# A change to a kernel

A Trainium2 kernel in Tile for eight cores. Each change is traced through the code before it is run; then its result is given, and at the end why.

## The inputs

From the reference program:

~~~python
kernel_name = 'mk_metaformer_d1_conv_nhwc256_r4_6ef7ac'
~~~

The reference program's inputs, by name, type and shape, before any split over the cores:

~~~text
x: bfloat16 [4, 48, 48, 64]
L0_conv_W_qkv: bfloat16 [64, 192]
L0_conv_b_qkv: bfloat16 [192]
L0_conv_W_proj: bfloat16 [64, 64]
L0_conv_b_proj: bfloat16 [64]
L0_ffn_router_w: bfloat16 [8, 64]
L0_ffn_w1: bfloat16 [8, 682, 64]
L0_ffn_w2: bfloat16 [8, 64, 682]
L0_ffn_w3: bfloat16 [8, 682, 64]
~~~

## The kernel

This version passes the check below.

~~~python
import numpy as np
import ml_dtypes
import concourse.bass as bass
from concourse import mybir
F32 = mybir.dt.float32
BF = mybir.dt.bfloat16
F16 = mybir.dt.float16
U16 = mybir.dt.uint16
U32 = mybir.dt.uint32
ALU = mybir.AluOpType
ACT = mybir.ActivationFunctionType
AX = mybir.AxisListType
CAP = 168
SORTED = (164, 140, 132, 124, 116, 112, 104, 100)
CAPS = (SORTED,) * 3
OFFS = tuple(tuple(sum(c[:e]) for e in range(9)) for c in CAPS)
HT = 114
NE = 8
CH = (2, 0, 1)
SCALE = 8 ** -0.5
def input_shard_spec():
    return {"x": (("core_a", "core_b"), None, None, None)}
def _consts():
    p = np.arange(128)
    inv = 1.0 / 10000.0 ** (np.arange(2) / 2.0)
    n = np.arange(64)
    d = p % 8
    pos = np.where(d[:, None] < 4, (n // 8)[None, :], (n % 8)[None, :])
    ang = pos * inv[d % 2][:, None]
    f = np.zeros((128, 0), np.float32)
    cols = {}
    def add(store, name, a):
        cols[name] = (store["w"], a.shape[1])
        store["a"].append(a)
        store["w"] += a.shape[1]
    fs = {"a": [], "w": 0}
    add(fs, "cos", np.cos(ang).astype(np.float32))
    add(fs, "sin", np.sin(ang).astype(np.float32))
    h = (p % 64) // 8
    add(fs, "hmask", (h[:, None] == np.arange(8)[None, :]).astype(np.float32))
    for c in range(2):
        add(fs, f"eoff{c}", np.tile(np.array(OFFS[c][1:], np.float32)[None, :], (128, 1)))
    add(fs, "tie", np.tile(np.arange(8, dtype=np.float32)[None, :] / 16, (128, 1)))
    add(fs, "capt", np.tile(np.array(CAPS, np.float32).reshape(1, 24), (128, 1)))
    add(fs, "io8", np.tile(1.0 * np.arange(8, dtype=np.float32)[None, :], (128, 1)))
    add(fs, "qmask", (p[:, None] // 16 == np.arange(8)[None, :]).astype(np.float32))
    add(fs, "mhalf", np.full((128, 4), -0.5, np.float32))
    add(fs, "identf", np.eye(128, dtype=np.float32)[:, 0:9])
    bs = {"a": [], "w": 0}
    add(bs, "ident", np.eye(128))
    add(bs, "tri", 1.0 * (p[:, None] < p[None, :]))
    for c in range(2):
        add(bs, f"eofb{c}", np.tile(1.0 * np.array(OFFS[c][:8])[None, :], (128, 1)))
    reg = np.where(n // 8 < 4, 0, np.where(n // 8 < 6, 1, 2))
    oh = (np.arange(3)[:, None] == reg[None, :]) * 1.0
    r1 = np.zeros((8, 128))
    r1[:3] = np.tile(oh, (1, 2))
    r2 = np.zeros((8, 512))
    r2[:3] = np.tile(-1e30 * (1 - oh), (1, 8))
    ss = {"a": [], "w": 0}
    add(ss, "noh", -np.kron(np.eye(8), np.ones((1, 64))))
    add(ss, "reg1", r1)
    add(ss, "reg2", r2)
    sa = np.concatenate(ss["a"], 1).astype(ml_dtypes.bfloat16)
    fa = np.concatenate(fs["a"], 1).astype(np.float32)
    ba = np.concatenate(bs["a"], 1).astype(ml_dtypes.bfloat16)
    io = (p[:, None] % 16 == p[None, :] % 16).astype(np.float16)
    return fa, ba, sa, io, cols
def kernel(tc, ins, outs):
    nc = tc.nc
    out = outs[0]
    fa, ba, sa, io, cols = _consts()
    sa_d = nc.inline_tensor(sa, "const_small")
    fa_d = nc.inline_tensor(fa, "const_f32")
    ba_d = nc.inline_tensor(ba, "const_bf16")
    io_d = nc.inline_tensor(io, "const_f16")
    import contextlib
    with contextlib.ExitStack() as es:
        cst = es.enter_context(tc.sbuf_pool(name="cst", bufs=1))
        wk = es.enter_context(tc.sbuf_pool(name="wk", bufs=1))
        ps = es.enter_context(tc.psum_pool(name="ps", bufs=1))
        V, A, G, T = nc.vector, nc.scalar, nc.gpsimd, nc.tensor
        SLS = [o[8] for o in OFFS]
        x = ins["x"]
        pid = nc.sync.partition_id()
        hh = pid % 2
        xf = x[0].rearrange("h w c -> (h w) c").rearrange("(t a p) c -> a p t c", a=2, p=128)
        xa = cst.tile([128, 9, 64], BF, name="xa")
        nc.sync.dma_start(out=xa[:, 6:9, :], in_=xf[bass.ds(hh, 1), :, 6:9, :].squeeze(0))
        nc.sync.dma_start(out=xa[:, 0:6, :], in_=xf[bass.ds(hh, 1), :, 0:6, :].squeeze(0))
        ba_s = cst.tile([128, ba.shape[1]], BF, name="ba_s")
        A.dma_start(out=ba_s[:], in_=ba_d[:, :])
        fa_s = cst.tile([128, fa.shape[1]], F32, name="fa_s")
        A.dma_start(out=fa_s[:], in_=fa_d[:, :])
        sa_s = cst.tile([128, sa.shape[1]], BF, name="sa_s")
        V.memset(sa_s[:], 0.0)
        A.dma_start(out=sa_s[0:8, :], in_=sa_d[:, :])
        ones = cst.tile([128, 384], BF, name="ones")
        V.memset(ones[:], 1.0)
        mxa = cst.tile([128, 3, 128], BF, name="mxa")
        V.memset(mxa[:], 0.0)
        def cf(name):
            o, w = cols[name]
            return fa_s[:, o:o + w]
        def cb(name):
            o, w = cols[name]
            return ba_s[:, o:o + w]
        def cs(name, r):
            o, w = cols[name]
            return sa_s[0:r, o:o + w]
        wqkv = cst.tile([65, 192], BF, name="wqkv")
        G.dma_start(out=wqkv[0:64, :], in_=ins["L0_conv_W_qkv"][:, :])
        G.dma_start(out=wqkv[64:65, :], in_=ins["L0_conv_b_qkv"][:].unsqueeze(0))
        wp = cst.tile([65, 64], BF, name="wp")
        G.dma_start(out=wp[0:64, :], in_=ins["L0_conv_W_proj"][:, :])
        G.dma_start(out=wp[64:65, :], in_=ins["L0_conv_b_proj"][:].unsqueeze(0))
        rw = cst.tile([8, 64], BF, name="rw")
        G.dma_start(out=rw[:], in_=ins["L0_ffn_router_w"][:, :])
        io_s = cst.tile([128, 128], F16, name="io_s")
        G.dma_start(out=io_s[:], in_=io_d[:, :])
        xr2 = x[0].rearrange("(r a) w c -> a r (w c)", a=2)
        xres = cst.tile([128, 3, 3, 64], BF, name="xres")
        for i in CH:
            r0 = 8 * i + 2
            segs = [(0, 8, r0)] if i < 2 else [(0, 6, r0), (6, 8, 0)]
            for (a, b, r) in segs:
                nc.sync.dma_start(
                    out=xres[16 * a:16 * b, i].rearrange("p s c -> p (s c)"),
                    in_=xr2[bass.ds(hh, 1), r:r + b - a, :].squeeze(0).rearrange("r (k d) -> r k d", k=16))
        wT, wtail = [], []
        WO = 16
        wTT = cst.tile([128, 2, WO + 2736], BF, name="wTT")
        wS = [cst.tile([128, 2, NE, 343], BF, name=f"wS{c}") for c in range(3)]
        perm = [cst.tile([1, 8], mybir.dt.int32, name=f"perm{c}") for c in range(3)]
        for t_, nm in enumerate(("L0_ffn_w1", "L0_ffn_w3")):
            t = wTT[:, t_:t_ + 1, :]
            u = cst.tile([128, 1, 16], BF, name=f"U{nm}")
            flat = ins[nm][:, :, :].rearrange("e h c -> (e h c)")
            wf = flat[0:2728 * 128].rearrange("(r k) -> r k", k=128) if t_ == 0 else flat[64:64 + 2727 * 128].rearrange("(r k) -> r k", k=128)
            last = 2728 - t_
            V.memset(t[:, 0, WO + 2727:], 0.0)
            V.memset(t[:, 0, WO - 1:WO], 0.0)
            nc.sync.dma_start_transpose(out=t[:, :, WO:WO + 2720], in_=wf[0:2720, :])
            nc.sync.dma_start_transpose(out=u[:], in_=wf[last - 16:last, :])
            wT.append(t)
            wtail.append(u)
        fl3 = ins["L0_ffn_w3"][:, :, :].rearrange("e h c -> (e h c)")
        edge = cst.tile([128, 1], BF, name="edge")
        G.dma_start(out=edge[64:128, :], in_=fl3[0:64].unsqueeze(1))
        G.dma_start(out=edge[0:64, :], in_=fl3[5455 * 64:5456 * 64].unsqueeze(1))
        w2n = cst.tile([128, 4, 684], BF, name="w2n")
        V.memset(w2n[:, :, 682:684], 0.0)
        nc.sync.dma_start(out=w2n[:, :, 0:682], in_=ins["L0_ffn_w2"][:, :, :].rearrange("e c h -> (e c) h").rearrange("(g p) h -> p g h", p=128))
        w2T = cst.tile([HT, 6, NE, 2, 64], BF, name="w2T")
        zz = cst.tile([128, 12 * 128], BF, name="zz")
        xd, xg = [], []
        for c in range(3):
            t = tc.dram_tile([SLS[c], 128], BF, name=f"xd{c}")
            xd.append(t)
            xg.append(cst.tile([128, 1, SLS[c]], BF, name=f"xg{c}"))
        def zero_xd():
            with tc.issue_after(rs_i[-1].ins):
                G.memset(zz[:], 0.0)
            for t, n in zip(xd, SLS):
                a = next(a for a in range(1, 13) if n % a == 0 and n // a <= 128)
                nc.sync.dma_start(out=t[:, :].rearrange("(p a) c -> p (a c)", a=a), in_=zz[0:n // a, 0:a * 128])
        def prep_w(g):
            for hf in range(2):
                tp = ps.tile([HT, 3, 128], BF, name="w2tp", tag="m0")
                for k in range(3):
                    o = 2 * HT * k + hf
                    T.transpose(tp[:, k, :], w2n[:, g, o:o + 2 * HT - 1:2], cb("ident"))
                A.copy(w2T[:, 3 * hf:3 * hf + 3, 2 * g:2 * g + 2, 0], tp[:].rearrange("p q (e c) -> p q e c", e=2))
                V.tensor_copy(w2T[:, 3 * hf:3 * hf + 3, 2 * g:2 * g + 2, 1], w2T[:, 3 * hf:3 * hf + 3, 2 * g:2 * g + 2, 0])
        wr = cst.tile([65, 128], BF, name="wr")
        wv4 = wqkv[:, 0:128].rearrange("p (a b c) -> p a b c", b=2, c=2)
        wr4 = wr[:, :].rearrange("p (a b c) -> p a b c", b=2, c=2)
        V.tensor_scalar(wr4[:, :, 0, :], wv4[:, :, 1, :], -1.0, None, ALU.mult)
        V.tensor_copy(wr4[:, :, 1, :], wv4[:, :, 0, :])
        rwx = cst.tile([9, 64], F32, name="rwx")
        rsum = cst.tile([8, 1], F32, name="rsum")
        rwT = cst.tile([64, 9], F32, name="rwT")
        rhi = cst.tile([65, 9], BF, name="rhi")
        rlo = cst.tile([65, 9], BF, name="rlo")
        wpT = cst.tile([64, 65], F32, name="wpT")
        m2f = cst.tile([65, 9], F32, name="m2f")
        mhi = cst.tile([65, 9], BF, name="mhi")
        mlo = cst.tile([65, 9], BF, name="mlo")
        def prep_router():
            V.memset(rwx[:], -1.0 / 64.0)
            V.tensor_reduce(rsum[:], rw[:], AX.X, ALU.add)
            V.tensor_scalar(rsum[:], rsum[:], -1.0 / 64.0, None, ALU.mult)
            V.tensor_scalar(rwx[0:8, :], rw[:], rsum[:], None, ALU.add)
            rt_ps = ps.tile([64, 9], F32, name="rt_ps", tag="w0")
            T.transpose(rt_ps[:], rwx[:], cf("identf")[0:9, 0:9])
            V.tensor_copy(rwT[:], rt_ps[:])
            V.tensor_copy(rhi[0:64], rwT[:])
            V.tensor_tensor(rlo[0:64], rwT[:], rhi[0:64], ALU.subtract)
            V.memset(rhi[64:65], 0.0)
            V.memset(rlo[64:65], 0.0)
            wpt_ps = ps.tile([64, 66], BF, name="wpt_ps", tag="w0")
            T.transpose(wpt_ps[:, 0:65], wp[:], cb("ident")[0:65, 0:65])
            V.tensor_copy(wpT[:], wpt_ps[:, 0:65])
            m2_ps = ps.tile([65, 9], F32, name="m2_ps", tag="w0")
            T.matmul(m2_ps[:], lhsT=wpT[:], rhs=rwT[:], start=True, stop=True)
            V.tensor_copy(m2f[:], m2_ps[:])
            V.tensor_copy(mhi[:], m2f[:])
            V.tensor_tensor(mlo[:], m2f[:], mhi[:], ALU.subtract)
        xnT, V2, QKbd, atw = [], [], [], []
        for c in range(3):
            t = cst.tile([65, 384], BF, name=f"xnT{c}")
            A.copy(t[64:65, :], ones[64:65, :])
            xnT.append(t)
            t = cst.tile([128, 3, 128], BF, name=f"QKbd{c}")
            V.memset(t[0:64, :, 64:128], 0.0)
            V.memset(t[64:128, :, 0:64], 0.0)
            QKbd.append(t)
        for c in range(3):
            t = cst.tile([128, 3, 2, 4, 2, 9], BF, name=f"V2{c}")
            V.memset(t[:], 0.0)
            V.memset(t[0:64, :, :, :, 0, 8:9], 1.0)
            V.memset(t[64:128, :, :, :, 1, 8:9], 1.0)
            V2.append(t)
            t = cst.tile([65, 384], BF, name=f"atw{c}")
            A.copy(t[64:65, :], ones[64:65, :])
            atw.append(t)
        xrTs = []
        for c in range(3):
            t = cst.tile([65, 384], BF, name=f"xrT{c}")
            A.activation(t[64:65, :], ones[64:65, :], ACT.Copy, scale=0.0)
            xrTs.append(t)
        yT = [cst.tile([128, SLS[c]], BF, name=f"yT{c}") for c in range(3)]
        x2a = cst.tile([128, 3, 3, 64], F32, name="x2a")
        gat = cst.tile([128, 3, 2, 3], F32, name="gat")
        grw = cst.tile([128, 3, 2, 3], F32, name="grw")
        rawsA = cst.tile([128, 3, 3, 9], F32, name="rawsA")
        t8A = cst.tile([128, 3, 3, 8], F32, name="t8A")
        rsA = cst.tile([128, 3, 3], F32, name="rsA")
        idrA = cst.tile([128, 3, 2, 3], F32, name="idrA")
        Ma = cst.tile([128, 3, 3, 8], BF, name="Ma")
        oha = cst.tile([128, 3, 2, 3, 8], F32, name="oha")
        xnda = cst.tile([128, 3, 3, 2, 64], BF, name="xnda")
        wid = cst.tile([128, 3, 24], U16, name="wid")
        mhalf = cf("mhalf")
        last_exp = []
        mt_i = []
        pe_last = []
        rs_i = []
        cnt = [0]
        def rsqrt(ci, dst, ssq, eps):
            v = wk.tile([128, 3], F32, name=f"rsv{ci}")
            V.tensor_scalar(v[:], ssq, 1.0 / 64.0, eps, ALU.mult, ALU.add)
            with tc.high_priority():
                rs_i.append(G.tensor_tensor(dst, v[:], mhalf[:, 0:3], ALU.pow))
        def ytag():
            cnt[0] += 1
            return ("m0", "s2")[cnt[0] % 2]
        def chunk(ci):
            i = CH[ci]
            nt = lambda shape, dt, name: wk.tile(shape, dt, name=f"{name}{ci}")
            pt = lambda shape, dt, name, tag: ps.tile(shape, dt, name=name, tag=f"{tag}{ci}")
            xt = xa[:, 3 * i:3 * i + 3, :]
            s = nt([128, 3], F32, "ln_s")
            V.tensor_reduce(s[:], xt, AX.X, ALU.add)
            xc = nt([128, 3, 64], F32, "ln_xc")
            V.scalar_tensor_tensor(xc[:], s[:].unsqueeze(2).to_broadcast([128, 3, 64]), -1.0 / 64.0, xt, ALU.mult, ALU.add)
            sq = nt([128, 3, 64], F32, "ln_sq")
            V.tensor_tensor(sq[:], xc[:], xc[:], ALU.mult)
            ssq = nt([128, 3], F32, "ln_ssq")
            V.tensor_reduce(ssq[:], sq[:], AX.X, ALU.add)
            rs = nt([128, 3], F32, "ln_rs")
            rsqrt(ci, rs[:], ssq[:], 1e-6)
            xn = nt([128, 3, 64], BF, "xn")
            V.tensor_tensor(xn[:], xc[:], rs[:].unsqueeze(2).to_broadcast([128, 3, 64]), ALU.mult)
            yield
            tp = pt([64, 384], BF, "tp", "m")
            for j in range(3):
                T.transpose(tp[:, 128 * j:128 * j + 128], xn[:, j, :], cb("ident"))
            XT = xnT[ci]
            A.copy(XT[0:64, :], tp[:])
            XT3 = XT[:].rearrange("p (j t) -> p j t", j=3)
            t1 = nt([128, 6, 64], BF, "rope1")
            t2 = nt([128, 6, 64], BF, "rope2")
            rot = nt([128, 6, 64], BF, "rot")
            for (w, dst, tab, tg) in ((wqkv, t1, "cos", "m"), (wr, t2, "sin", "m")):
                qk = pt([128, 2, 192], F32, "qk", tg)
                for a in range(2):
                    for g in range(2):
                        T.matmul(qk[64 * g:64 * g + 64, a, :], lhsT=w[:, 64 * a:64 * a + 64],
                                 rhs=XT3[:, :, 64 * g:64 * g + 64], start=True, stop=True)
                V.tensor_tensor(dst[:], qk[:].rearrange("p a (j n) -> p (a j) n", j=3), cf(tab).unsqueeze(1).to_broadcast([128, 6, 64]), ALU.mult)
            V.tensor_tensor(rot[:], t1[:], t2[:], ALU.add)
            yield
            bd = QKbd[ci]
            for g in range(2):
                G.tensor_copy(bd[64 * g:64 * g + 64, :, 64 * g:64 * g + 64], rot[64 * g:64 * g + 64, 0:3])
            ex = nt([128, 3, 8, 64], BF, "qkex")
            hm = cf("hmask")
            for h in (7, 0, 1, 2, 6, 3, 4, 5):
                if h >= 6:
                    A.activation(ex[:, :, h, :], rot[:, 3:6], ACT.Copy, scale=hm[:, h:h + 1])
                else:
                    V.tensor_scalar(ex[:, :, h, :], rot[:, 3:6], hm[:, h:h + 1], None, ALU.mult)
            vp = pt([128, 3, 2, 4, 8], F32, "vp", "m")
            wv = wqkv[:, 128:192].rearrange("p (a b d) -> p b a d", b=2, d=8)
            for j in range(3):
                for a in range(2):
                    for b in range(2):
                        T.matmul(vp[64 * b:64 * b + 64, j, a], lhsT=XT3[:, j, 64 * a:64 * a + 64], rhs=wv[:, b], start=True, stop=True)
            v2 = V2[ci]
            for b in range(2):
                A.copy(v2[64 * b:64 * b + 64, :, :, :, b, 0:8].rearrange("p j a h d -> p (j a) h d"), vp[64 * b:64 * b + 64].rearrange("p j a h d -> p (j a) h d"))
            xrp = pt([64, 384], BF, "xrp", "m")
            for q in range(3):
                T.transpose(xrp[:, 128 * q:128 * q + 128], xres[:, i, q, :], cb("ident"))
            xrT = xrTs[ci]
            A.copy(xrT[0:64, :], xrp[:])
            yield
            pv = pt([128, 3, 4, 2, 2, 9], F32, "pv", "m")
            at = nt([128, 3, 4, 2, 8], BF, "at")
            msk = (i == 2)
            for j in range(3):
                S = ps.tile([128, 512], F32, name="S", tag=("s0", "w0", "s1", "s2")[(3 * ci + j) % 4])
                cnt[0] += 1
                T.matmul(S[:], lhsT=bd[:, j, :], rhs=ex[:, j].rearrange("p h n -> p (h n)"), start=True, stop=not msk)
                if msk:
                    T.matmul(S[:], lhsT=cs("reg1", 128), rhs=cs("reg2", 128), start=False, stop=True)
                mx = mxa[:, ci]
                V.tensor_reduce(mx[:, 0:8], S[:].rearrange("p (h n) -> p h n", h=8), AX.X, ALU.max)
                mt = ps.tile([128, 128], BF, name="mt", tag="w1")
                T.transpose(mt[:], mx, cb("ident"))
                mT = nt([128, 128], BF, "mT")
                mt_i.append(V.tensor_copy(mT[:], mt[:]))
                T.matmul(S[:], lhsT=mT[:], rhs=cs("noh", 128), start=False, stop=True, skip_group_check=True)
                Pr = nt([128, 512], BF, f"Pr{j}_")
                last_exp.append(A.activation(Pr[:], S[:], ACT.Exp, scale=SCALE))
                PT = nt([128, 4, 128], BF, f"PT{j}_")
                nc.sync.dma_start_transpose(out=PT[:], in_=Pr[:])
                yield
                for h in range(4):
                    T.matmul(pv[:, j, h].rearrange("p a b d -> p a (b d)"), lhsT=PT[:, h, :], rhs=v2[:, j, :, h].rearrange("p a b d -> p a (b d)"), start=True, stop=True)
            rec = nt([128, 12, 2, 2], F32, "rec")
            pv5 = pv[:].rearrange("p j h a b d -> p (j h) a b d")
            V.reciprocal(rec[:], pv5[:, :, :, :, 8])
            for a in range(2):
                V.tensor_tensor(at[64 * a:64 * a + 64].rearrange("p j h b d -> p (j h) b d"), pv5[64 * a:64 * a + 64, :, a, :, 0:8],
                                rec[64 * a:64 * a + 64, :, a].unsqueeze(3).to_broadcast([64, 12, 2, 8]), ALU.mult)
            atp = pt([64, 3, 2, 64], BF, "atp", "m")
            for j in range(3):
                atp_i = T.transpose(atp[:, j].rearrange("p g n -> p (g n)"), at[:, j].rearrange("p h b d -> p (h b d)"), cb("ident"))
            pe_last.append(atp_i)
            AW = atw[ci][0:64, :].rearrange("p (s w) -> p s w", s=8)
            for j in range(3):
                src = atp[:, j].rearrange("p g (s u) -> p g s u", s=8)
                for (u0, u1) in ([(0, 8)] if j < 2 else [(0, 6), (6, 8)]):
                    w0 = (16 * j + 4 + 2 * u0) % 48
                    dst = AW[:, :, w0:w0 + 2 * (u1 - u0)].rearrange("p s (u g) -> p g s u", g=2)
                    A.copy(dst, src[:, :, :, u0:u1])
            yield
            A3 = atw[ci][:].rearrange("p (t s) -> p t s", s=3)
            raw = pt([128, 3, 9], F32, "raw", "m")
            for q in range(3):
                xs = xrT[:, 128 * q:128 * q + 128]
                T.matmul(raw[:, q, :], lhsT=xs, rhs=rhi[:], start=True, stop=False)
                T.matmul(raw[:, q, :], lhsT=xs, rhs=rlo[:], start=False, stop=False)
                T.matmul(raw[:, q, :], lhsT=A3[:, :, q], rhs=mhi[:], start=False, stop=False)
                T.matmul(raw[:, q, :], lhsT=A3[:, :, q], rhs=mlo[:], start=False, stop=True)
            raws = rawsA[:, ci]
            V.tensor_copy(raws, raw[:])
            pr = pt([128, 3, 64], F32, "pr", "m")
            for q in range(3):
                T.matmul(pr[:, q, :], lhsT=A3[:, :, q], rhs=wp[:], start=True, stop=True)
            x2 = x2a[:, ci]
            V.tensor_tensor(x2, pr[:], xres[:, i], ALU.add)
            sq = nt([128, 3, 64], F32, "ln_sq")
            ssq = nt([128, 3], F32, "ln_ssq")
            for q in range(3):
                A.activation(sq[:, q], x2[:, q], ACT.Square, bias=raws[:, q, 8:9], accum_out=ssq[:, q:q + 1])
            rs = rsA[:, ci]
            rsqrt(ci, rs, ssq[:], 1e-5)
            xc = nt([128, 3, 64], F32, "ln_xc")
            V.tensor_tensor(xc[:], x2, raws[:, :, 8:9].to_broadcast([128, 3, 64]), ALU.add)
            yield
            B8 = [128, 3, 8]
            t8 = t8A[:, ci]
            e8 = nt([128, 3, 8], U32, "e8")
            for q in range(3):
                V.max(t8[:, q, :], raws[:, q, 0:8])
            for q in range(3):
                V.max_index(e8[:, q, :], t8[:, q, :], raws[:, q, 0:8])
            oh = oha[:, ci]
            V.tensor_tensor(oh, e8[:, :, 0:2].rearrange("p q k -> p k q").unsqueeze(3).to_broadcast([128, 2, 3, 8]),
                            cf("io8").unsqueeze(1).unsqueeze(1).to_broadcast([128, 2, 3, 8]), ALU.is_equal)
            M = Ma[:, ci]
            B28 = [128, 2, 3, 8]
            if True:
                Me = nt([128, 3, 8], BF, "Me")
                V.tensor_tensor(Me[:], oh[:, 0], oh[:, 1], ALU.add)
                rtag = f"m{ci}" if ci < 2 else ytag()
                ce = ps.tile([128, 8], F32, name=f"ce{ci}", tag=rtag)
                for q in range(3):
                    T.matmul(ce[:], lhsT=ones[:, 0:128], rhs=Me[:, q, :], start=(q == 0), stop=(q == 2))
                yield
                ca = nt([128, 8], F32, "ca")
                V.tensor_tensor(ca[:], ce[:], cf("tie"), ALU.subtract)
                gr = nt([128, 8, 8], F32, "gr")
                V.tensor_tensor(gr[:], ca[:].unsqueeze(1).to_broadcast([128, 8, 8]), ca[:].unsqueeze(2).to_broadcast([128, 8, 8]), ALU.is_gt)
                er = nt([128, 8], F32, "er")
                V.tensor_reduce(er[:], gr[:], AX.X, ALU.add)
                orr = nt(B28, F32, "orr")
                rsel = nt([128, 2, 3], F32, "rsel")
                V.tensor_tensor(orr[:], oh, er[:].unsqueeze(1).unsqueeze(1).to_broadcast(B28), ALU.mult)
                V.tensor_reduce(rsel[:], orr[:], AX.X, ALU.add)
                V.tensor_tensor(orr[:], rsel[:].unsqueeze(3).to_broadcast(B28), cf("io8").unsqueeze(1).unsqueeze(1).to_broadcast(B28), ALU.is_equal)
                oh = orr[:]
            V.tensor_tensor(M, oh[:, 0], oh[:, 1], ALU.add)
            rk = ps.tile([128, 3, 8], F32, name=f"rk{ci}", tag=rtag)
            for q in range(3):
                T.matmul(rk[:, q, :], lhsT=ones[0:1, 0:128], rhs=cb(f"eofb{min(ci, 1)}")[0:1, :], start=True, stop=False)
                T.matmul(rk[:, q, :], lhsT=cb("tri"), rhs=M[:, q, :], start=False, stop=(q == 0))
                for qp in range(q):
                    T.matmul(rk[:, q, :], lhsT=ones[:, 0:128], rhs=M[:, qp, :], start=False, stop=(qp == q - 1))
            xnd = xnda[:, ci]
            V.tensor_tensor(xnd[:, :, 0, :], xc[:], rs.unsqueeze(2).to_broadcast([128, 3, 64]), ALU.mult)
            A.copy(xnd[:, :, 1, :], xnd[:, :, 0, :])
            rks = nt([128, 3, 8], F32, "rks")
            inv = nt([128, 3, 8], F32, "inv")
            V.tensor_tensor(inv[:], rk[:], cf(f"eoff{min(ci, 1)}").unsqueeze(1).to_broadcast(B8), ALU.is_ge)
            V.scalar_tensor_tensor(rks[:], inv[:], 65536.0, rk[:], ALU.mult, ALU.add)
            tt = nt(B28, F32, "tt")
            idr = idrA[:, ci]
            V.tensor_tensor(tt[:], oh, rks[:].unsqueeze(1).to_broadcast(B28), ALU.mult)
            V.tensor_reduce(idr, tt[:], AX.X, ALU.add)
            iu = nt([128, 2, 3], U32, "iu")
            V.tensor_copy(iu[:], idr)
            if True:
                pq = nt([1, 8, 8], F32, "pq")
                V.tensor_tensor(pq[:], er[0:1].unsqueeze(1).to_broadcast([1, 8, 8]), cf("io8")[0:1].unsqueeze(2).to_broadcast([1, 8, 8]), ALU.is_equal)
                V.tensor_tensor(pq[:], pq[:], cf("io8")[0:1].unsqueeze(1).to_broadcast([1, 8, 8]), ALU.mult)
                pf = nt([1, 8], F32, "pf")
                V.tensor_reduce(pf[:], pq[:], AX.X, ALU.add)
                V.tensor_copy(perm[ci][:], pf[:])
            yield
            scs = []
            nfree = (4, 3, 6)[ci]
            for q in range(3):
                for k in range(2):
                  with tc.issue_after(rs_i[4 + ci].ins) if len(scs) >= nfree else contextlib.nullcontext():
                    sc = G.indirect_dma_start(xd[ci][:, :], bass.IndirectOffsetOnAxis(ap=iu[:, k, q:q + 1], axis=0),
                                              xnd[:, q].rearrange("p a c -> p (a c)"), None, oob_is_err=False)
                    for o in scs:
                        tc.declare_no_dep(sc.ins, o.ins, reason="disjoint rows")
                    scs.append(sc)
            xt_i = nc.sync.dma_start_transpose(out=xg[ci][:], in_=xd[ci][:, :])
            for o in scs:
                tc.add_manual_dep(xt_i.ins, o.ins.name, mybir.DependencyInfo(mybir.DependencyClass.Sync, mybir.DependencyReason.DATA), reason="gather after all scatters")
            yield
        def gates():
            nt = lambda shape, dt, name: wk.tile(shape, dt, name=name)
            R9 = [128, 9, 9]
            f = lambda ap: ap.rearrange("p c q e -> p (c q) e")
            raws, t8 = f(rawsA[:]), f(t8A[:])
            rs = rsA[:].rearrange("p c q -> p (c q)")
            d9 = nt(R9, F32, "d9")
            G.tensor_tensor(d9[:, :, 0:8], raws[:, :, 0:8], t8[:, :, 0:1].to_broadcast([128, 9, 8]), ALU.subtract)
            G.tensor_tensor(d9[:, :, 8], t8[:, :, 1], t8[:, :, 0], ALU.subtract)
            G.tensor_tensor(d9[:], d9[:], rs.unsqueeze(2).to_broadcast(R9), ALU.mult)
            th = nt(R9, F32, "th")
            with tc.issue_after(silus[5].ins):
                A.activation(th[:], d9[:], ACT.Tanh, scale=0.5)
            z = nt(R9, F32, "z")
            with tc.issue_after(hprods[14].ins):
                V.tensor_scalar(z[:], th[:], -1.0, 1.0, ALU.mult, ALU.add)
            V.reciprocal(z[:], z[:])
            V.scalar_tensor_tensor(z[:], th[:], 1.0, z[:], ALU.add, ALU.mult)
            Z = nt([128, 9], F32, "Z")
            V.tensor_reduce(Z[:], z[:, :, 0:8], AX.X, ALU.add)
            den = nt([128, 9], F32, "den")
            V.tensor_scalar(den[:], Z[:], 1e-9, 1.0, ALU.mult, ALU.add)
            V.tensor_tensor(den[:], den[:], z[:, :, 8], ALU.add)
            dn = den[:].rearrange("p (c q) -> p c q", c=3)
            V.reciprocal(grw[:, :, 0, :], dn)
            V.tensor_tensor(grw[:, :, 1, :], grw[:, :, 0, :], z[:, :, 8].rearrange("p (c q) -> p c q", c=3), ALU.mult)
            val = nt([128, 3, 2, 3], F32, "val")
            V.tensor_scalar(val[:], idrA[:], 60000.0, None, ALU.is_lt)
            V.tensor_tensor(gat[:], grw[:], val[:], ALU.mult)
            yield
        def wids():
            idx = wk.tile([128, 3, 2, 3], F32, name="idx")
            D = wk.tile([128, 3, 6, 8], F16, name="D")
            for ci in range(3):
                G.tensor_scalar(idx[:, ci], idrA[:, ci], float(SLS[ci] - 1), None, ALU.min)
            G.tensor_tensor(D[:].rearrange("p c a b -> p (c a) b"), idx[:].rearrange("p c k s -> p (c k s)").unsqueeze(2).to_broadcast([128, 18, 8]),
                            cf("qmask").unsqueeze(1).to_broadcast([128, 18, 8]), ALU.mult)
            wps = ps.tile([128, 3, 2, 24], F32, name="wps", tag=ytag())
            T.matmul(wps[:].rearrange("p c k s -> p (c k s)"), lhsT=io_s[:], rhs=D[:].rearrange("p c a b -> p (c a b)"), start=True, stop=True)
            for k in range(2):
                V.tensor_copy(wid[64 * k:64 * k + 64], wps[64 * k:64 * k + 64, :, k])
        def tails():
            for t_, (u, t) in enumerate(zip(wtail, wT)):
                with tc.issue_after(last_exp[0].ins):
                    A.copy(t[:, 0, WO + 2720:WO + 2728 - t_], u[:, 0, 8 + t_:16])
            with tc.issue_after(last_exp[0].ins):
                A.copy(wT[1][64:128, 0, WO - 1:WO], edge[64:128, :])
            with tc.issue_after(last_exp[0].ins):
                A.copy(wT[1][0:64, 0, WO + 2727:WO + 2728], edge[0:64, :])
        def perm_load(c, eng):
            return nc.values_load_multi_w_load_instructions(perm[c][0:1, :], engines=[eng], min_val=0, max_val=7,
                                                            skip_runtime_bounds_check_because="the table is a permutation of 0..7 by construction")[1]
        def stage(c):
            rs_ = perm_load(c, mybir.EngineType.SP)
            for r in range(NE):
                nc.sync.dma_start(out=wS[c][:, :, r, :], in_=wTT[:, :, bass.ds(rs_[r] * 341 + (WO - 1), 343)])
        silus, hprods = [], []
        HB = [("w0", "w1"), ("s0", "s1"), ("m1", "m2")]
        yps = {}
        def ffn_h(c, e, hf):
            hb = HB[(2 * (NE * c + e) + hf) % 3]
            cp, o = CAPS[c][e], OFFS[c][e]
            h1 = ps.tile([HT, 3, cp], F32, name="h1", tag=hb[0])
            h3 = ps.tile([HT, 3, cp], F32, name="h3", tag=hb[1])
            for m in range(3):
                r = 1 + HT * m
                for (hp, t, p) in ((h1, 0, hf), (h3, 1, 1 - hf)):
                    lo = 64 * p
                    rr = r - (1 if (hp is h3 and hf == 0) else 0)
                    w = wS[c][lo:lo + 64, t, e, rr:rr + HT]
                    T.matmul(hp[:, m, :], lhsT=w, rhs=xg[c][lo:lo + 64, 0, o:o + cp], start=True, stop=True)
            hs_f = wk.tile([HT, 3 * CAP], BF, name="hsil", bufs=4)
            hh_f = wk.tile([HT, 3 * CAP], BF, name="hprod", bufs=4)
            hs_t = hs_f[:, 0:3 * cp].rearrange("p (m c) -> p m c", m=3)
            hh_t = hh_f[:, 0:3 * cp].rearrange("p (m c) -> p m c", m=3)
            with tc.issue_after(last_exp[-1].ins):
                silus.append(A.activation(hs_t, h1[:], ACT.Silu))
            hprods.append(V.tensor_tensor(hh_t, hs_t, h3[:], ALU.mult))
            return hh_t
        pregs = {}
        def ffn_y(c, e, hf, ht):
            eb = e - e % 3
            o, b, cp = OFFS[c][e], OFFS[c][eb], CAPS[c][e]
            if e % 3 == 0 and hf == 0:
                w = OFFS[c][min(eb + 3, NE)] - b
                yps[c] = ps.tile([128, w], F32, name="yp", tag=ytag())
            yp = yps[c]
            if c not in pregs:
                pregs[c] = perm_load(c, mybir.EngineType.PE)
            for m in range(3):
                w = w2T[:, 3 * hf + m, bass.ds(pregs[c][e], 1)].squeeze(1)
                T.matmul(yp[:, o - b:o - b + cp], lhsT=w.rearrange("p d c -> p (d c)"),
                         rhs=ht[:, m, :], start=(hf == 0 and m == 0), stop=(hf == 1 and m == 2))
            if hf == 1 and (e % 3 == 2 or e == NE - 1):
                A.copy(yT[c][:, b:o + cp], yp[:])
        obs = []
        def combine(ci):
            g = wk.tile([128, 384], BF, name="yg", bufs=2)
            G.indirect_copy(g[:], yT[ci][:], wid[:, ci, :], True)
            pab = ps.tile([128, 3, 2, 64], F32, name="pab", tag=ytag())
            o1 = wk.tile([128, 3, 64], F32, name="o1", bufs=2)
            ob = cst.tile([128, 3, 64], BF, name=f"ob{ci}")
            for q in range(3):
                T.matmul(pab[:, q].rearrange("p k c -> p (k c)"), lhsT=g[:, 128 * q:128 * q + 128], rhs=cb("ident"), start=True, stop=True)
            for q in range(3):
                V.scalar_tensor_tensor(o1[:, q, :], pab[:, q, 0], gat[:, ci, 0, q:q + 1], x2a[:, ci, q, :], ALU.mult, ALU.add)
            for q in range(3):
                V.scalar_tensor_tensor(ob[:, q, :], pab[:, q, 1], gat[:, ci, 1, q:q + 1], o1[:, q, :], ALU.mult, ALU.add)
            obs.append(ob)
        def spill_flag():
            ct = ps.tile([1, 24], F32, name="ct", tag=("m0", "s2")[(cnt[0] + 1) % 2])
            for q in range(3):
                T.matmul(ct[:].rearrange("p (c e) -> p c e", c=3), lhsT=ones[:, 0:1], rhs=Ma[:, :, q, :], start=(q == 0), stop=(q == 2))
            cm = cst.tile([1, 1], F32, name="cm")
            cx = cst.tile([1, 24], F32, name="cx")
            V.tensor_tensor(cx[:], ct[:], cf("capt")[0:1], ALU.subtract)
            V.tensor_reduce(cm[:], cx[:], AX.X, ALU.max)
            V.tensor_scalar(cm[:], cm[:], 0.0, None, ALU.max)
            ci_ = cst.tile([1, 1], mybir.dt.int32, name="cmi")
            V.tensor_copy(ci_[:], cm[:])
            return ci_
        def spill_fix():
            sx = cst.tile([128, 384], BF, name="sx")
            go = cst.tile([128, 2, 3, 8], F32, name="sgo")
            dg = cst.tile([128, 2, 3], F32, name="sdg")
            with tc.For_i(0, 3) as ci:
                xnd = xnda[:, bass.ds(ci, 1)].squeeze(1)
                sp = ps.tile([128, 384], BF, name="spx", tag="w0")
                for q in range(3):
                    T.transpose(sp[:, 128 * q:128 * q + 128], xnd[:, q].rearrange("p a c -> p (a c)"), cb("ident"))
                A.copy(sx[:], sp[:])
                V.tensor_tensor(dg[:], grw[:, bass.ds(ci, 1)].squeeze(1), gat[:, bass.ds(ci, 1)].squeeze(1), ALU.subtract)
                V.tensor_tensor(go[:], oha[:, bass.ds(ci, 1)].squeeze(1), dg[:].unsqueeze(3).to_broadcast([128, 2, 3, 8]), ALU.mult)
                V.tensor_tensor(go[:, 0], go[:, 0], go[:, 1], ALU.add)
                with tc.For_i(0, NE) as e:
                    hp = []
                    wst = wk.tile([128, 2, 342], BF, name="wst")
                    for t, w in enumerate(wT):
                        V.tensor_copy(wst[0:64, t], w[0:64, 0, bass.ds(WO + 341 * e, 342)])
                        V.tensor_copy(wst[64:128, t], w[64:128, 0, bass.ds(WO - t + 341 * e, 342)])
                    w2st = wk.tile([HT, 6, 64], BF, name="w2st")
                    V.tensor_copy(w2st[:], w2T[:, :, bass.ds(e, 1), 0, :].squeeze(2))
                    for m in range(6):
                        r = HT * (m % 3)
                        pr2 = []
                        for t, w in enumerate(wT):
                            lo = 64 * ((m // 3) ^ t)
                            h = ps.tile([HT, 384], F32, name=f"sh{t}", tag=HB[m % 3][t])
                            T.matmul(h[:], lhsT=wst[lo:lo + 64, t, r:r + HT], rhs=sx[lo:lo + 64, :], start=True, stop=True)
                            pr2.append(h)
                        u = wk.tile([HT, 384], BF, name="shs", bufs=2)
                        A.activation(u[:], pr2[0][:], ACT.Silu)
                        v = wk.tile([HT, 384], BF, name="shp", bufs=6)
                        V.tensor_tensor(v[:], u[:], pr2[1][:], ALU.mult)
                        hp.append(v)
                    y = ps.tile([128, 3, 64], F32, name="sy", tag="m0")
                    for q in range(3):
                        for m in range(6):
                            T.matmul(y[:, q], lhsT=hp[m][:, 128 * q:128 * q + 128], rhs=w2st[:, m], start=(m == 0), stop=(m == 5))
                    x2 = x2a[:, bass.ds(ci, 1)].squeeze(1)
                    t3 = wk.tile([128, 3, 64], F32, name="st3")
                    V.tensor_tensor(t3[:], y[:], go[:, 0, :, bass.ds(e, 1)].to_broadcast([128, 3, 64]), ALU.mult)
                    V.tensor_tensor(x2, x2, t3[:], ALU.add)
        gens = [chunk(ci) for ci in range(3)]
        def run(ci, n):
            for _ in range(n):
                next(gens[ci], None)
        run(0, 1)
        run(1, 1)
        run(2, 1)
        zero_xd()
        run(0, 5)
        run(1, 5)
        with tc.issue_after(mt_i[4].ins):
            prep_router()
        run(2, 5)
        run(0, 4)
        run(1, 2)
        run(0, 1)
        run(1, 2)
        tails()
        stage(0)
        for g in range(4):
            prep_w(g)
        stage(1)
        run(2, 2)
        run(1, 1)
        run(2, 1)
        seq = [(c, e) for c in range(3) for e in range(NE)]
        halves = [(c, e, hf) for (c, e) in seq for hf in range(2)]
        done = {}
        nh = 0
        warm = ps.tile([128, 512], F32, name="warm", tag="s2")
        for _ in range(60):
            with tc.issue_after(pe_last[2].ins):
                T.matmul(warm[:, 0:128], lhsT=ones[:, 0:128], rhs=cb("ident"), start=True, stop=True)
        N = len(halves)
        def ffn(n0, n1):
            with tc.manual_schedule(engines={mybir.EngineType.PE}):
                for n in range(n0, n1):
                    if n < N:
                        done[n] = ffn_h(*halves[n])
                    for m in ([n - 4, n - 3] if n >= 4 and n % 2 == 0 else []):
                        c, e, hf = halves[m]
                        ffn_y(c, e, hf, done[m])
                        if c > 0 and e == 2 and hf == 1:
                            combine(c - 1)
        KIF = 2 * NE + 5
        ffn(0, 3)
        run(2, 1)
        ffn(3, 5)
        run(2, 1)
        ffn(5, 8)
        stage(2)
        cmi = spill_flag()
        over = nc.values_load(cmi[0:1, 0:1], min_val=0, max_val=384)
        ffn(8, 12)
        ffn(12, 15)
        wids()
        next(gates())
        ffn(15, KIF)
        with tc.If(over > 0):
            spill_fix()
        ffn(KIF, N + 4)
        with tc.manual_schedule(engines={mybir.EngineType.PE}):
            combine(2)
        every = [cst.tile([128, 8, 192], BF, name=f"ev{c}") for c in range(3)]
        with tc.collective(replica_groups=[list(range(8))], shared_outs=[e[:] for e in every], sems=3) as cc:
            for c in range(3):
                cc.remote_dma_broadcast_einops(every[c][:], obs[c][:].rearrange("p s c -> p (s c)"), remote_sem=cc.sems[c], repeat="R p f -> S p R f")
            for c in range(3):
                cc.wait_inc(cc.sems[c], 16, acquire=[every[c][:]])
        q = 0
        for c in range(3):
            i = CH[c]
            for r in range(8):
                b, h_ = r // 2, r % 2
                segs = [(0, 8)] if i < 2 else [(0, 6), (6, 8)]
                for (a0, a1) in segs:
                    h0 = (16 * i + 4 + h_ + 2 * a0) % 48
                    dst = out[b, h0:h0 + 2 * (a1 - a0) - 1:2, :, :].rearrange("h w c -> h (w c)").rearrange("h (k d) -> h k d", k=16)
                    eng = nc.sync if c < 2 else (nc.scalar, nc.gpsimd)[q % 2]
                    q += 1 if c == 2 else 0
                    st = eng.dma_start(out=dst, in_=every[c][16 * a0:16 * a1, r, :])
                    if c < 2:
                        prev = st
                    else:
                        tc.add_manual_dep(st.ins, prev.ins.name, mybir.DependencyInfo(mybir.DependencyClass.Sync, mybir.DependencyReason.DATA), reason="stores in order")
~~~

## The check

Each version is built for the chip and then run in the instruction-level simulator with its race detector on. The run must end, and the outputs must be finite and agree with the reference within bounds. A version can fail by a data race, a semaphore race, a deadlock, NaN or inf, wrong values, a read of memory that it has not written, or a refusal by the build. The simulator fills memory that was never written with NaN and refuses most reads of bytes that still belong to an earlier tile. Tile gives a tile its slot at its first write; tiles of one tag take their slots in the order in which the code first writes them, while other ready work may be reordered; a deadlock over slots is found when the kernel is built.

## Change 1, to the kernel above

~~~diff
--- before.py
+++ after.py
@@ -166,7 +166,7 @@
                 nc.sync.dma_start(out=t[:, :].rearrange("(p a) c -> p (a c)", a=a), in_=zz[0:n // a, 0:a * 128])
         def prep_w(g):
             for hf in range(2):
-                tp = ps.tile([HT, 3, 128], BF, name="w2tp", tag="m0")
+                tp = ps.tile([HT, 3, 128], BF, name="w2tp", tag=("s0", "s1")[hf])
                 for k in range(3):
                     o = 2 * HT * k + hf
                     T.transpose(tp[:, k, :], w2n[:, g, o:o + 2 * HT - 1:2], cb("ident"))
@@ -246,6 +246,7 @@
         mt_i = []
         pe_last = []
         rs_i = []
+        sc_last = []
         cnt = [0]
         def rsqrt(ci, dst, ssq, eps):
             v = wk.tile([128, 3], F32, name=f"rsv{ci}")
@@ -396,7 +397,7 @@
             if True:
                 Me = nt([128, 3, 8], BF, "Me")
                 V.tensor_tensor(Me[:], oh[:, 0], oh[:, 1], ALU.add)
-                rtag = f"m{ci}" if ci < 2 else ytag()
+                rtag = ("m0", "m1", "s2")[ci]
                 ce = ps.tile([128, 8], F32, name=f"ce{ci}", tag=rtag)
                 for q in range(3):
                     T.matmul(ce[:], lhsT=ones[:, 0:128], rhs=Me[:, q, :], start=(q == 0), stop=(q == 2))
@@ -416,7 +417,8 @@
             V.tensor_tensor(M, oh[:, 0], oh[:, 1], ALU.add)
             rk = ps.tile([128, 3, 8], F32, name=f"rk{ci}", tag=rtag)
             for q in range(3):
-                T.matmul(rk[:, q, :], lhsT=ones[0:1, 0:128], rhs=cb(f"eofb{min(ci, 1)}")[0:1, :], start=True, stop=False)
+                with tc.issue_after(hms[2].ins) if ci == 2 and q == 0 else contextlib.nullcontext():
+                    T.matmul(rk[:, q, :], lhsT=ones[0:1, 0:128], rhs=cb(f"eofb{min(ci, 1)}")[0:1, :], start=True, stop=False)
                 T.matmul(rk[:, q, :], lhsT=cb("tri"), rhs=M[:, q, :], start=False, stop=(q == 0))
                 for qp in range(q):
                     T.matmul(rk[:, q, :], lhsT=ones[:, 0:128], rhs=M[:, qp, :], start=False, stop=(qp == q - 1))
@@ -451,6 +453,7 @@
                     for o in scs:
                         tc.declare_no_dep(sc.ins, o.ins, reason="disjoint rows")
                     scs.append(sc)
+            sc_last.append(sc)
             xt_i = nc.sync.dma_start_transpose(out=xg[ci][:], in_=xd[ci][:, :])
             for o in scs:
                 tc.add_manual_dep(xt_i.ins, o.ins.name, mybir.DependencyInfo(mybir.DependencyClass.Sync, mybir.DependencyReason.DATA), reason="gather after all scatters")
@@ -462,8 +465,10 @@
             raws, t8 = f(rawsA[:]), f(t8A[:])
             rs = rsA[:].rearrange("p c q -> p (c q)")
             d9 = nt(R9, F32, "d9")
-            G.tensor_tensor(d9[:, :, 0:8], raws[:, :, 0:8], t8[:, :, 0:1].to_broadcast([128, 9, 8]), ALU.subtract)
-            G.tensor_tensor(d9[:, :, 8], t8[:, :, 1], t8[:, :, 0], ALU.subtract)
+            with tc.issue_after(sc_last[2].ins):
+                G.tensor_tensor(d9[:, :, 0:8], raws[:, :, 0:8], t8[:, :, 0:1].to_broadcast([128, 9, 8]), ALU.subtract)
+            with tc.issue_after(sc_last[2].ins):
+                G.tensor_tensor(d9[:, :, 8], t8[:, :, 1], t8[:, :, 0], ALU.subtract)
             G.tensor_tensor(d9[:], d9[:], rs.unsqueeze(2).to_broadcast(R9), ALU.mult)
             th = nt(R9, F32, "th")
             with tc.issue_after(silus[5].ins):
@@ -489,6 +494,7 @@
             idx = wk.tile([128, 3, 2, 3], F32, name="idx")
             D = wk.tile([128, 3, 6, 8], F16, name="D")
             for ci in range(3):
+              with tc.issue_after(sc_last[2].ins):
                 G.tensor_scalar(idx[:, ci], idrA[:, ci], float(SLS[ci] - 1), None, ALU.min)
             G.tensor_tensor(D[:].rearrange("p c a b -> p (c a) b"), idx[:].rearrange("p c k s -> p (c k s)").unsqueeze(2).to_broadcast([128, 18, 8]),
                             cf("qmask").unsqueeze(1).to_broadcast([128, 18, 8]), ALU.mult)
@@ -511,7 +517,7 @@
             rs_ = perm_load(c, mybir.EngineType.SP)
             for r in range(NE):
                 nc.sync.dma_start(out=wS[c][:, :, r, :], in_=wTT[:, :, bass.ds(rs_[r] * 341 + (WO - 1), 343)])
-        silus, hprods = [], []
+        silus, hprods, hms = [], [], []
         HB = [("w0", "w1"), ("s0", "s1"), ("m1", "m2")]
         yps = {}
         def ffn_h(c, e, hf):
@@ -525,7 +531,8 @@
                     lo = 64 * p
                     rr = r - (1 if (hp is h3 and hf == 0) else 0)
                     w = wS[c][lo:lo + 64, t, e, rr:rr + HT]
-                    T.matmul(hp[:, m, :], lhsT=w, rhs=xg[c][lo:lo + 64, 0, o:o + cp], start=True, stop=True)
+                    mi = T.matmul(hp[:, m, :], lhsT=w, rhs=xg[c][lo:lo + 64, 0, o:o + cp], start=True, stop=True)
+            hms.append(mi)
             hs_f = wk.tile([HT, 3 * CAP], BF, name="hsil", bufs=4)
             hh_f = wk.tile([HT, 3 * CAP], BF, name="hprod", bufs=4)
             hs_t = hs_f[:, 0:3 * cp].rearrange("p (m c) -> p m c", m=3)
@@ -567,6 +574,7 @@
         def spill_flag():
             ct = ps.tile([1, 24], F32, name="ct", tag=("m0", "s2")[(cnt[0] + 1) % 2])
             for q in range(3):
+              with tc.issue_after(hms[5].ins) if q == 0 else contextlib.nullcontext():
                 T.matmul(ct[:].rearrange("p (c e) -> p c e", c=3), lhsT=ones[:, 0:1], rhs=Ma[:, :, q, :], start=(q == 0), stop=(q == 2))
             cm = cst.tile([1, 1], F32, name="cm")
             cx = cst.tile([1, 24], F32, name="cx")
@@ -610,7 +618,7 @@
                         v = wk.tile([HT, 384], BF, name="shp", bufs=6)
                         V.tensor_tensor(v[:], u[:], pr2[1][:], ALU.mult)
                         hp.append(v)
-                    y = ps.tile([128, 3, 64], F32, name="sy", tag="m0")
+                    y = ps.tile([128, 3, 64], F32, name="sy", tag=("m0", "s2")[(cnt[0] + 1) % 2])
                     for q in range(3):
                         for m in range(6):
                             T.matmul(y[:, q], lhsT=hp[m][:, 128 * q:128 * q + 128], rhs=w2st[:, m], start=(m == 0), stop=(m == 5))
@@ -647,7 +655,8 @@
         halves = [(c, e, hf) for (c, e) in seq for hf in range(2)]
         done = {}
         nh = 0
-        warm = ps.tile([128, 512], F32, name="warm", tag="s2")
+        warm = ps.tile([128, 512], F32, name="warm", tag="m1")
+        cnt[0] = 1
         for _ in range(60):
             with tc.issue_after(pe_last[2].ins):
                 T.matmul(warm[:, 0:128], lhsT=ones[:, 0:128], rhs=cb("ident"), start=True, stop=True)
~~~

### Trace

1. Hunks in order.
 - `prep_w`: `w2tp` moves from tag `m0` to `s0`/`s1`, by `hf`.
 - `sc_last` list added, filled with each chunk's last scatter.
 - `rtag` becomes `("m0","m1","s2")[ci]`, so chunk 2's `ce`/`rk` sit in `s2` and no `ytag()` call is made.
 - First `rk` matmul of chunk 2 is put after `hms[2]`.
 - `d9` and `idx` on Pool are put after `sc_last[2]`.
 - `hms` collects the last matmul of each `ffn_h`.
 - First `ct` matmul is put after `hms[5]`.
 - `sy` takes the tag opposite to the last `ytag()`.
 - `warm` moves from `s2` to `m1`, and `cnt[0] = 1` is set.

2. Do the new list names exist when read? Yields of a chunk: 1 after `xn`, 2 after `rot`, 3 after `xrT`, 4 to 6 in the `j` loop, 7 after the `AW` copies, 8 after `xc`, 9 after `ce`, 10 after `perm`, 11 after the gather. Chunk 2 goes 1, 6, 8, 9 before the FFN. `ffn(0, 3)` then fills `hms[0..2]`, and the next `run(2, 1)` (9 to 10) reads `hms[2]`, which exists. The following `run(2, 1)` reaches 11 and appends `sc_last[2]`; chunks 0 and 1 reached 11 earlier, in that order, so index 2 is chunk 2. `spill_flag` runs after `ffn(5, 8)`, with `hms[0..7]`. `wids` and `gates` run later still. `hms` and `sc_last` are bound before the first `run`. `mi` is the `m=2` matmul of `h3`.

3. `w2tp` in `s0`/`s1`. Who held those slots? S tiles use `(3*ci+j)%4`: chunk 0 takes s0, w0, s1; chunk 1 takes s2, s0, w0; chunk 2 takes s1, s2, s0. All nine are in code before `prep_w`, since chunk 2 is at yield 6, and their last reader, the Exp, stands in the same stretch. The next users are `h1`/`h3` at n=1, after the four `prep_w` calls, whose copies are in code just behind the transposes. Each `w2tp` is 3 x 128 x 2 = 768 bytes, within one bank. Output partitions start at 0. Each tag alternates cleanly.

4. `ce2` in `s2`. It is written before yield 9, but its reader `V.tensor_tensor(ca[:], ce[:], ...)` comes after `ffn(0, 3)`. Does any `s2` tile stand between them in code? Under the old place of `warm` there would be one; it is now `tag="m1"`. `ffn(0, 3)` takes w0/w1, s0/s1, m1/m2. None is `s2`, so `ce2` is released by `ca` before `rk2` takes the slot.

5. `warm` in `m1`. Earlier `m1` tiles belong to chunk 1, and `rk1` is read by `inv` and `rks` before yield 10, reached before `warm`. `warm` is released by its own sixty matmuls, which are put after `pe_last[2]`, chunk 2's `atp`, from run(2, 2). The next `m1` tile is `h1` at n=2, which overwrites with `start=True`. No cycle here, and the bank's old bits are cleared by that flag.

6. Could `rk2` behind `hms[2]` close a cycle? `hms[2]` needs slots m1 (`warm`) and m2 (`pr2` of chunk 2, read by `x2` before yield 8), plus `wS[0]` and `xg[0]`, which come from chunk 0. Chunk 0's late scatters wait for `rs_i[4]`, chunk 1's second rsqrt. None needs `rk2`. `ffn(3, 5)` wants w0/w1 and s0/s1, freed by the Silus of n=0 and n=1; these wait for `last_exp[-1]`, already past. The edge points forward.

7. Only the q=0 first matmul of `rk` carries the edge. Can the q=1 `start=True` matmul slip ahead, so that the later q=0 start clears its bits? The Trainium skill's PSUM page says a `first_mm` clears the whole bank on the quadrants written, so this would lose a partial sum. Tile gives TensorE instructions of one tensor in one bank queue order, in the order traced; q=1 thus stays behind q=0's `tri` matmul. The three groups run one after another. `ct` is a single accumulation over one region, so its q=1 and q=2 follow q=0 by plain write-after-write.

8. The new parity, run by hand, with `cnt[0] = 1`.
 - n=4, m=0: cnt 2, `yp(0,0..2)` in m0; closed by the copy at m=5, n=8.
 - `spill_flag` after `ffn(5, 8)`: `(2+1)%2 = 1`, `ct` in s2; the open `yp` is in m0, so no clash. Its predecessor in s2 is `rk2`, read before yield 10.
 - n=10, m=6: cnt 3, s2, after `cx` reads `ct`; closed at m=11, n=14.
 - `wids` after `ffn(12, 15)`: cnt 4, m0, whose `yp` closed at n=8.
 - n=16, m=12: cnt 5, s2; closed at m=15, n=18.
 - n=20, m=16: cnt 6, `yp(1,0..2)` in m0, after `wid` reads `wps`.
 `ffn(15, KIF)` ends at n=20, so `yp(1)` in m0 is open across the `If`.

9. `sy` inside the `If`: `(6+1)%2 = 1`, s2, free since n=18. Had it stayed m0 it would have met the open tile. The other tags there, w0/w1, s0/s1, m1/m2, have their Silu and product readers in code before the `If`.

10. Later trips: n=24, m=21: `combine(0)` takes cnt 7, s2, and `yp(1)` was just copied. n=26, m=22: cnt 8, m0. n=32, m=28: cnt 9, s2, after `pab` is read. n=36, m=32: cnt 10, m0. n=40: `combine(1)`, cnt 11, s2. n=42: m0; n=48: cnt 13, s2; `combine(2)` last, cnt 14, m0. In each case the earlier holder's reader stands before the new tile in code.

11. Pool edges. `d9` and `idx` read `rawsA`, `t8A`, `idrA`, all written by Vector for the three chunks, and data dependences on those tiles remain. Do the scatters of chunk 2 wait for anything behind these? They need `iu`, `xnd` and the zeroed `xd[2]`; none comes from `gates` or `wids`. `nfree` is 6 for chunk 2, so no further edge. `wps` waits for `D`, hence for the scatters, hence for `rk2` and `hms[2]`; the `yp(1)` at n=20 waits for `wps`. That is a forward chain. `hprods[14]` exists at `gates`, after `ffn(12, 15)`.

12. `ct` behind `hms[5]`: n=5 uses m1/m2, freed by the n=2 Silu and product. Neither needs `ct`. The register load of `cmi` follows `ct`, and only the `If` consumes it.

13. Weighing. No operand changes engine or memory, no read loses its writer, and every PSUM slot's last reader precedes the next tenant in code. The riskiest new access is `ce2` living in `s2` across `ffn(0, 3)`; the line `warm = ps.tile([128, 512], F32, name="warm", tag="m1")` closes it, and the `sy` tag expression closes the matching one in the spill path. The remaining doubt is scheduling across the held `rk` start. The forecast is a pass.

Verdict before the run: it passes the check (chance of passing: 85 in 100).

### Result

The version passed the check.

## Why change 1 passed

A near version deadlocked:

~~~text
concourse.bass_interp.DeadlockException: Deadlock detected!
Tile sy_1644 (needed by I-1553, BassTileConditionalBlock from kernel.py::688) is waiting for a slot of tag 'm0' of pool 'ps' (bufs=1); all of that tag's slots are held by yp_1528.
If the tiles on a line above must be live at the same time, raise bufs= for their tag or give some of them another tag.
Core 0, ins I-1670, InstMatmult from kernel.py::534 deadlocked waiting for instruction I-1621, InstMatmult from kernel.py::614 to start in instruction I-1670
Core 0, ins I-1670, InstMatmult from kernel.py::534 deadlocked waiting for instruction I-1570, InstMatmult from kernel.py::595 to start in instruction I-1670
[cut]
~~~

From that version to this one:

~~~diff
--- before.py
+++ after.py
@@ -619,5 +619,5 @@
                         V.tensor_tensor(v[:], u[:], pr2[1][:], ALU.mult)
                         hp.append(v)
-                    y = ps.tile([128, 3, 64], F32, name="sy", tag="m0")
+                    y = ps.tile([128, 3, 64], F32, name="sy", tag=("m0", "s2")[(cnt[0] + 1) % 2])
                     for q in range(3):
                         for m in range(6):
~~~

The easiest place to break is the spill path. `with tc.If(over > 0)` is scheduled as one unit (Tile's rule), and `y` (`sy`) needs a slot inside it while one `yp` is still open.

With `cnt[0] = 1`, the `ytag()` calls before the `If` fall at n=4, n=10, `wids`, n=16 and n=20, giving counts 2 to 6. At count 6, `yp(1, 0..2)` takes `m0`. `KIF` is 21, so `ffn(15, KIF)` ends at n=20, and that tile's closing matmul and its `A.copy` into `yT` come only at m=21, n=24, after the `If`.

The near version leaves `sy` on `tag="m0"`. Its message says that `sy_1644`, needed by the conditional block, waits for `m0`, "held by yp_1528" with bufs=1. By the count above, `yp_1528` is likely `yp(1, 0..2)`. The block needs a slot whose release stands behind it.

`tag=("m0", "s2")[(cnt[0] + 1) % 2]` evaluates to index 7 % 2 = 1, which is `s2`. The last `s2` tenant, the `yp` opened at n=16, was copied out at m=15, n=18.

In the starting kernel the parity was opposite: nine increments in the S loop and one `ytag()` for chunk 2 put the n=20 `yp` at count 15, `s2`, so `sy` on `m0` was safe there.

On a chip. No chip run of this version is shown, and a pass in the simulator leaves that open.

The trace in hindsight. The forecast was right, and for the right cause. Step 9 decided it, on step 8's count: "Had it stayed m0 it would have met the open tile", which is what the near version's message reports. The counts 2 to 14, the copy points at n=8, 14, 18 and 24, and the yields all recount correctly.

One false detail, in step 6: w0/w1 and s0/s1 "freed by the Silus of n=0 and n=1". The Silus free `h1` in `w0` and `s0`; `h3` in `w1` and `s1` is freed by the `hprods` products. The conclusion stands, since those products also precede in code.

The pass settles, for the check, the doubt over "scheduling across the held `rk` start" named in step 13. No step rested on left-out lines.

To carry over. When a change shifts the parity of a counter that picks alternating PSUM tags, recount which tag is open where a conditional block is placed, and check every fixed tag used inside that block against it.
